# A change to a kernel

A Trainium2 kernel in raw Bass. Each change is traced through the code before it is run; then its result is given, and at the end why.

## The inputs

From the reference program:

~~~python
kernel_name = 'mk_seq_preln_d1_jaxref_r8_f59ed2'
_drawn_inputs = setup_inputs
def setup_inputs(seed: int=0):
    np.random.seed(seed)
    _w = jnp.asarray
    def _L0_attn_setup():
        import jax, jax.numpy as jnp
        import numpy as np
        NUM_HEADS = 16
        def _stablemax3_s(x):
            pos = 1.0 + x * (1.0 + 0.5 * x * (1.0 + x / 3.0))
            neg = 1.0 / (1.0 - x * (1.0 - 0.5 * x * (1.0 - x / 3.0)))
            return jnp.where(x >= 0, pos, neg)
        def stablemax3(logits, axis=-1):
            logits = logits - jnp.max(logits, axis=axis, keepdims=True)
            s = _stablemax3_s(logits)
            return s / jnp.sum(s, axis=axis, keepdims=True)
        key = jax.random.key(seed)
        k1, k2, k3 = jax.random.split(key, 3)
        B, S, D = (2, 256, 128)
        x = jax.random.normal(k1, (B, S, D), dtype=jnp.float32)
        w_qkv = jax.random.normal(k2, (3 * D, D), dtype=jnp.float32) * 0.02
        w_out = jax.random.normal(k3, (D, D), dtype=jnp.float32) * 0.02
        b_out = jnp.zeros((D,), dtype=jnp.float32)
        return {'x': x, 'w_qkv': w_qkv, 'w_out': w_out, 'b_out': b_out}
    _L0_attn_in = _L0_attn_setup()
    def _L0_ffn_setup():
        import jax, jax.numpy as jnp
        import numpy as np
        B, S, D, F, E, K = (4, 256, 128, 512, 4, 2)
        key = jax.random.key(seed)
        k = jax.random.split(key, 6)
        x = jax.random.normal(k[0], (B, S, D), jnp.float32)
        router_w = jax.random.normal(k[1], (D, E), jnp.float32) * D ** (-0.5)
        router_b = jnp.zeros((E,), jnp.float32)
        w1 = jax.random.normal(k[2], (E, D, F), jnp.float32) * 0.02
        w3 = jax.random.normal(k[3], (E, D, F), jnp.float32) * 0.02
        w2 = jax.random.normal(k[4], (E, F, D), jnp.float32) * 0.02
        return {'x': x, 'router_w': router_w, 'router_b': router_b, 'w1': w1, 'w3': w3, 'w2': w2}
    _L0_ffn_in = _L0_ffn_setup()
    _d = {'L0_attn_x': _L0_attn_in['x'], 'L0_attn_w_qkv': _L0_attn_in['w_qkv'], 'L0_attn_w_out': _L0_attn_in['w_out'], 'L0_attn_b_out': _L0_attn_in['b_out'], 'L0_ffn_router_w': _L0_ffn_in['router_w'], 'L0_ffn_router_b': _L0_ffn_in['router_b'], 'L0_ffn_w1': _L0_ffn_in['w1'], 'L0_ffn_w3': _L0_ffn_in['w3'], 'L0_ffn_w2': _L0_ffn_in['w2']}
    _x0 = _d['L0_attn_x']
    _d['L0_attn_x'] = jax.random.normal(jax.random.fold_in(jax.random.key(seed), 1), (32, 256, 128), dtype=_x0.dtype)
    del _x0
    return _d
def setup_inputs(seed=0):
    import zlib
    import numpy as np
    out = dict(_drawn_inputs(seed))
    spreads = {'L0_attn_b_out': (0.0, 0.1), 'L0_ffn_router_b': (0.0, 0.8)}
    factors = {'L0_attn_w_qkv': 8.0,
     'L0_attn_w_out': 8.0,
     'L0_ffn_router_w': 8.0,
     'L0_ffn_w1': 6.373,
     'L0_ffn_w3': 6.343,
     'L0_ffn_w2': 6.352}
    for name, (base, spread) in spreads.items():
        noise = np.random.default_rng([zlib.crc32(name.encode()), seed]).standard_normal(out[name].shape)
        drawn = base * np.exp(spread * noise) if base else spread * noise
        out[name] = jnp.asarray(drawn.astype(out[name].dtype))
    for name, factor in factors.items():
        out[name] = (out[name] * factor).astype(out[name].dtype)
    return out
~~~

## The kernel

This version passes the check below. Parts that the changes do not touch are left out, as marked.

~~~python
import concourse.bass as bass
from concourse import mybir
from contextlib import ExitStack
def attention_then_experts_kernel(nc: bass.Bass, x: bass.AP, w_qkv: bass.AP, w_out: bass.AP, b_out: bass.AP,
                                  router_w: bass.AP, router_b: bass.AP, w1: bass.AP, w3: bass.AP, w2: bass.AP,
                                  out: bass.AP):
    F32 = mybir.dt.float32
    F32R = mybir.dt.float32r
    ALU = mybir.AluOpType
    ACT = mybir.ActivationFunctionType
    AX = mybir.AxisListType
    B, S, D = x.shape
    E, _, F = w1.shape
    H = 16
    HD = D // H
    SCALE = float(HD) ** -0.5
    EPS = 1e-5
    C = S // 128
    G = H // 4
    FB = F // 128
    NB = E * FB
    U = G * C
    TILE = 32
    TERMS = 4
    HALF = 64
    MROW = 124
    STEP = HALF // HD
    GP = H // 2
    UP = NB // 2
    scratch = nc.dram_tensor("qk_scratch", [4, 128, S], F32).ap()
    gate_scratch = nc.dram_tensor("gate_scratch", [128, C * E], F32).ap()
    def row_to_all(ap, n):
        return bass.AP(ap.tensor, ap.offset, [[0, 128], [1, n]])
    ctx = ExitStack()
    with ctx:
        def sb(name, shape, dt=F32):
            return ctx.enter_context(nc.sbuf_tensor(name, shape, dt))
        def sem(name):
            return ctx.enter_context(nc.semaphore(name))
# ... lines 40 to 49 left out
        earlier = sb("earlier", [128, E, E])
        x_in = sb("x_in", [128, C, D])
        xn = sb("xn", [128, C, D])
        xn_T = sb("xn_T", [128, S])
# ... lines 54 to 106 left out
        sc = ctx.enter_context(nc.psum_tensor("sc", [128, 2, 4 * S], F32))
        banks = ctx.enter_context(nc.psum_tensor("banks", [128, 3, 2 * S], F32))
# ... lines 109 to 112 left out
        misc = ctx.enter_context(nc.psum_tensor("misc", [128, 512], F32))
# ... lines 114 to 117 left out
        def qk_out_of(m):
            return up_b if isinstance(m, int) and m == 1 else misc[:]
        low = banks[:, 0:2, :].rearrange("p a t -> p (a t)")
        def distance_buf(m, u):
            if isinstance(m, int) and 0 <= m < 2:
                return (sc[:, 0, :], sc[:, 1, :], (spare, low)[m])[u % 3]
            return sc[:, u % 2, :]
# ... lines 125 to 154 left out
        qk_out = sem("qk_out")
        qk_hi_ok = sem("qk_hi_ok")
        qk_ok = sem("qk_ok")
        v_full = sem("v_full")
        v_ok = sem("v_ok")
# ... lines 160 to 180 left out
        attnT_ok = sem("attnT_ok")
        res_full = sem("res_full")
# ... lines 183 to 207 left out
        TILED = 16 * 2 * TERMS
        STACKED = 16 * 12
        RANK = 2 + E.bit_length() - 1
        GATE = 4
        def no(i, off):
            return 2 * i + off
        def has(i, off):
            return not isinstance(i, int) or 0 <= no(i, off) < B
        def after(eng, s, count):
            if not isinstance(count, int) or count > 0:
                eng.wait_ge(s, count)
        def settled(n):
            return not isinstance(n, int) or n >= 2
        def pair_count(i, off, each):
            return (i + off // 2 + 1) * each
        def over_batches(eng, half_a, half_b):
            for n in range(-2, 4):
                half_a(n // 2, n % 2)
                half_b(n // 2, n % 2)
            with eng.Fori(2, B // 2 - 2) as i:
                for off in range(2):
                    half_a(i, off)
                    half_b(i, off)
            for n in range(B - 4, B):
                half_a(n // 2, n % 2)
                half_b(n // 2, n % 2)
        LATE = B - 2
        def late_set(m, u):
            if m == LATE:
                return late_sets[(0, 1, 2, 0, 1, 0, 1, 0)[u]]
            return late_sets[1 - u % 2]
        def late_used(m, u):
            v = UP * (m - LATE) + u
            return UP * LATE + (v - 1 if v >= 5 else v - 2)
        def late_expert(c, e):
            return sc[:, 1, 2 * S * c + D * e:2 * S * c + D * (e + 1)] if e < E - 1 else banks[:, 2, D * c:D * (c + 1)]
        def blank_stacks(eng, par):
            if par == 0:
                eng.wait_ge(xn_ok, 1)
            eng.memset(k_stack[par][:].bitcast(F32), 0.0).then_inc(blank[par], 1)
            eng.memset(q_pad[par][:].bitcast(F32), 0.0).then_inc(blank[par], 1)
        def tile_rows(tile, r):
            return tile[r::TERMS, :, :].bitcast(F32)
        def tile_part(part):
            return scratch[part].rearrange("(g e) t -> e g t", g=G)
        def stack_rows(stack, r):
            return stack[r::STEP, :, :].bitcast(F32)
        def stack_part(part):
            return scratch[part].rearrange("(g e) t -> e g t", g=GP)
        def pad_rows(pad, r, j):
            return pad[HALF * j + r:HALF * (j + 1):STEP, :, j, :].bitcast(F32)
        def pad_part(part, j):
            return scratch[part].rearrange("(g j d) t -> j d g t", g=GP, j=2)[j]
# ... lines 261 to 263 left out
            def other_weights():
                sp.dma_start(poly[:, 4, 0:3 * D].rearrange("p (s d) -> p s d", s=3),
                             w_qkv.rearrange("(s o) d -> o s d", s=3)).then_inc(ld_proj, 16)
                sp.dma_start(poly[:, 4, 3 * D:4 * D], w_out).then_inc(ld_proj, 16)
                sp.dma_start(b_out_all[:], row_to_all(b_out, D)).then_inc(ld_bias, 16)
                sp.dma_start(router_b_all[:], row_to_all(router_b, E)).then_inc(ld_bias, 16)
                sp.dma_start(rw[:], router_w).then_inc(ld_bias, 16)
            def value(v):
                if not isinstance(v, int):
                    sp.compute_val(v)
                return v
            def address(offset):
                value(offset)
                value(offset * 4)
                return offset
            def batch_at(t, offset):
                return bass.AP(t.tensor, offset, [[D, 128], [128 * D, C], [1, D]])
# ... lines 281 to 352 left out
            def drain():
                for m in (B - 2, B - 1):
                    sp.wait_ge(acc_ok, m + 1)
                    sp.dma_start(batch_at(out, m * S * D), y_acc[m % 2][:]).then_inc(stored[m % 2], 16)
# ... lines 357 to 361 left out
        def _(pool):
# ... lines 363 to 375 left out
            def gate_hidden(m, u):
                pool.wait_ge(hid_ok, UP * m + u + 1)
                h = hid[:, 2 * u:2 * u + 2, :].rearrange("p k (c t) -> p k c t", c=C)
                by_token = gate_all[:, :, :, 2 * u // FB].rearrange("p t c -> p c t")
                nc.gpsimd.tensor_tensor(h, h, by_token.unsqueeze(1).to_broadcast([128, 2, C, 128]),
                                        ALU.mult).then_inc(gated, 1)
            def low_weights(k, lo, hi):
                pool.wait_ge(w_hi_ok, k + 1)
                nc.gpsimd.tensor_tensor(lo[:].rearrange("p e f -> p (e f)"),
                                        hid[:, NB // 2 * k:NB // 2 * (k + 1), :].rearrange("p n t -> p (n t)"),
                                        hi[:].rearrange("p e f -> p (e f)").bitcast(F32),
                                        ALU.subtract).then_inc(split_ok, 1)
            def first_half(i, off):
                if has(i, off + 1) and not (isinstance(i, int) and no(i, off) == -1):
                    m = no(i, off) + 1
                    pool.wait_ge(qk_out, m)
                    after(pool, qk_stored, 16 * m)
                    nc.gpsimd.tensor_tensor(qk_split[:, 0, :], qk[:], zero[:].to_broadcast([128, 2 * S]),
# ... lines 394 to 415 left out
            def second_half(i, off):
                lo, hi = (0 if has(i, off - 1) else C), (2 * C if has(i, off + 2) else C)
                if lo < hi:
# ... lines 419 to 441 left out
                    nc.gpsimd.drain()
                    for t in range(lo, C if isinstance(i, int) and no(i, off) == -2 else hi):
                        dst, src = ((xn2[:, t, :], y_acc[(off - 1) % 2][:, t, :]) if t < C
                                    else (xn[:, t - C, :], x_in[:, t - C, :]))
                        ins = nc.gpsimd.tensor_scalar(dst, src, mean_var[:, t, 0:1], rstd[:, t:t + 1], ALU.subtract,
                                                      ALU.mult)
# ... lines 448 to 453 left out
                if has(i, off - 1):
# ... lines 455 to 460 left out
                    nc.gpsimd.tensor_tensor(xn2_lo[:], xn2_T[:], xn2_hi[:].bitcast(F32),
                                            ALU.subtract).then_inc(xn2_lo_ok, 1)
                    if settled(no(i, off)) and has(i, off + 2):
                        n = no(i, off)
                        pool.wait_ge(xnT_ok, n + 3)
                        after(pool, qk_full, n + 2)
                        nc.gpsimd.tensor_tensor(xn_split[:, 0, :], xn_T[:], zero[:].to_broadcast([128, S]),
                                                ALU.add).then_inc(xn_hi_ok, 1)
                        pool.wait_ge(xn_hi_ok, n - 1)
                        nc.gpsimd.tensor_tensor(xn_split[:, 1, :], xn_T[:], xn_split[:, 0, :].bitcast(F32),
                                                ALU.subtract).then_inc(xn_lo_ok, 1)
                    pool.wait_ge(compared, m + 1)
# ... lines 473 to 481 left out
                    while j:
                        pool.wait_ge(rank_step, RANK * m + step)
                        dst = above[:, :, :, 0:j] if j > 1 else rank[:].unsqueeze(3)
                        nc.gpsimd.tensor_tensor(dst, above[:, :, :, 0:j], above[:, :, :, j:2 * j],
                                                ALU.add).then_inc(rank_step, 1)
# ... lines 487 to 496 left out
            def drain():
# ... lines 498 to 516 left out
                                        above[:].rearrange("p c i j -> p (c i j)"),
                                        equal[:].rearrange("p c i j -> p (c i j)"), ALU.add).then_inc(rank_step, 1)
                j, step = E // 2, 2
                while j:
                    pool.wait_ge(rank_step, RANK * m + step)
                    dst = above[:, :, :, 0:j] if j > 1 else rank[:].unsqueeze(3)
                    nc.gpsimd.tensor_tensor(dst, above[:, :, :, 0:j], above[:, :, :, j:2 * j],
                                            ALU.add).then_inc(rank_step, 1)
                    j, step = j // 2, step + 1
            over_batches(pool, first_half, second_half)
            drain()
        @block.scalar
        def _(act):
            def first_half(i, off):
                n = no(i, off)
                if has(i, off - 2):
                    act.preload_act_table_set("silu_and_others")
                def square(u):
                    if not has(i, off):
                        return
                    k = U * n + u
                    act.wait_ge(w_full, k + 1)
                    after(act, poly_ok, k - 1 if u > 1 else k - u)
                    nc.scalar.activation(w_sq[:, u % 2, :], distance_buf(n, u),
                                         ACT.Square).then_inc(sq_ok, 1)
                def silu(u):
                    if not has(i, off - 2):
                        return
                    k = UP * (n - 2) + u
                    act.wait_ge(a_full, k + 1)
                    after(act, hid_ok, k - 1 if u > 1 else k - u)
                    nc.scalar.activation(silu_a[:, u % 2, :], up_a[:], ACT.Silu).then_inc(silu_ok, 1)
                silu(0)
                if isinstance(i, int) and n == -1:
                    act.wait_ge(qk_stored, 16)
                    for r, part in enumerate((0, 0, 2, 2)):
                        nc.scalar.dma_start(tile_rows(q_tile, r), tile_part(part)).then_inc(tiled, 16)
                    act.wait_ge(blank[0], 2)
                    for r, part in enumerate((1, 3, 1, 3)):
                        nc.scalar.dma_start(stack_rows(k_stack[0], r), stack_part(part)).then_inc(stacked[0], 16)
                def values_copied():
                    m, par = n + 1, (off + 1) % 2
                    if isinstance(i, int) and m < 2:
                        act.wait_ge(consts_v, 3 + 2 * par)
                    act.wait_ge(v_full, m + 1)
                    after(act, pv_full, G * (m - 1))
                    nc.scalar.copy(v_pad[par][:, :, :, 16:16 + HD],
                                   misc[:, 0:C * D].rearrange("p (c h d) -> p c h d", c=C, d=HD)).then_inc(v_ok, 1)
                def values_T_copied():
                    act.wait_ge(pv_full, G * n)
                    after(act, oq_full, n - 1)
                    nc.scalar.copy(o_T[:], pv).then_inc(o_ok, 1)
                def attention_T_copied():
                    m = n - 1
                    act.wait_ge(attnT_full, m + 1)
                    after(act, res_full, m)
                    nc.scalar.copy(attn_T[:], misc[:, 0:S]).then_inc(attnT_ok, 1)
                early = isinstance(i, int) and n == 1
                square(0)
                square(1)
                if settled(n):
                    if has(i, off + 1):
                        values_copied()
                    silu(1)
                    values_T_copied()
                    square(2)
                    silu(2)
                    square(3)
                    silu(3)
                    square(4)
                    silu(4)
                    square(5)
                    silu(5)
                    square(6)
                    attention_T_copied()
                    silu(6)
                    square(7)
                    silu(7)
                    return
                if early:
                    square(2)
                    square(3)
                    square(4)
                if has(i, off + 1):
                    values_copied()
                if has(i, off - 1):
                    values_T_copied()
                silu(1)
                if not early:
                    square(2)
                silu(2)
                if not early:
                    square(3)
                silu(3)
                if not early:
                    square(4)
                silu(4)
                square(5)
                if early:
                    square(6)
                if has(i, off - 1):
                    attention_T_copied()
                silu(5)
                if not early:
                    square(6)
                silu(6)
                square(7)
                silu(7)
            def second_half(i, off):
                n = no(i, off)
                if has(i, off - 2) or n == -2:
                    act.preload_act_table_set("natural_log_exp_and_others")
                def high_weights(k, hi):
                    nc.scalar.copy(hi[:].rearrange("p e f -> p (e f)"),
                                   hid[:, NB // 2 * k:NB // 2 * (k + 1), :].rearrange("p n t -> p (n t)")
                                   ).then_inc(w_hi_ok, 1)
                def log_of(g):
                    act.wait_ge(poly_ok, U * n + C * (g + 1))
                    nc.scalar.activation(poly[:, C * g:C * (g + 1), :], poly[:, C * g:C * (g + 1), :], ACT.Ln,
                                         bias=two[:]).then_inc(ln_ok, 1)
                def weights_of(g):
                    act.wait_ge(ln_ok, G * n + g + 1)
                    nc.scalar.activation(poly[:, C * g:C * (g + 1), :], poly[:, C * g:C * (g + 1), :], ACT.Exp,
                                         scale=-1.0).then_inc(p_ok, 1)
                if has(i, off):
                    log_of(0)
                if settled(n):
                    log_of(1)
                lo, hi = (0 if has(i, off - 1) else C), (2 * C if has(i, off + 2) else C)
                if lo < hi:
                    k = n + 2
# ... lines 648 to 653 left out
                if isinstance(i, int) and n == -1:
# ... lines 655 to 659 left out
                    act.wait_ge(xnT_full, 2)
                    nc.scalar.copy(xn_T[:], misc[:, S:2 * S]).then_inc(xnT_ok, 1)
                    act.wait_ge(ld_w1, 16)
                    high_weights(0, w1_hi)
                if settled(n):
                    log_of(2)
                    weights_of(0)
# ... lines 667 to 670 left out
                for g in range(G):
                    if settled(n):
                        break
                    if has(i, off) and g < G - 1:
# ... lines 675 to 685 left out
            def drain():
                def silu(m, u):
                    k = UP * m + u
                    act.wait_ge(a_full, k + 1)
                    after(act, hid_ok, k - 1 if u > 1 else k - u)
                    nc.scalar.activation(silu_a[:, u % 2, :], late_set(m, u)[0], ACT.Silu).then_inc(silu_ok, 1)
                m, k, s = B - 1, B + 2, slice(0, C)
# ... lines 693 to 723 left out
        def _(dve):
            nc.vector.memset(two[:], 2.0).then_inc(consts_v, 1)
            def projections():
                dve.wait_ge(wT_full, 1)
                by_part = misc[:].rearrange("p (s d) -> p s d", s=4)
                for part, factor in ((0, 1.0), (1, -SCALE), (2, 1.0), (3, 1.0)):
                    nc.vector.tensor_scalar(proj_T[:, part, :], by_part[:, part, :], factor, None,
                                            ALU.mult).then_inc(proj_ok, 1)
            def blank_values(par):
                nc.vector.memset(v_pad[par][:], 0.0).then_inc(consts_v, 1)
                dve.wait_ge(consts_v, 2 + 2 * par)
                nc.vector.memset(v_pad[par][:, :, :, 16 + HD], 1.0).then_inc(consts_v, 1)
            def input_statistics(m):
                dve.wait_ge(x_loaded, 16 * (m + 1))
                for c in range(C):
                    nc.vector.bn_stats(stats[:, C + c, :], x_in[:, c, :])
            def attention_added(i, off):
                n = no(i, off)
                m, par = n - 1, (off - 1) % 2
                dve.wait_ge(res_full, m + 1)
                dve.wait_ge(xres_ok, m + 1)
                after(dve, stored[par], pair_count(i, off - 3, 16))
                for c in range(C):
                    nc.vector.tensor_tensor(y_acc[par][:, c, :], misc[:, c * D:(c + 1) * D],
                                            x_resb[:, c, :], ALU.add).then_inc(y_ok, 1)
            def first_half(i, off):
                n = no(i, off)
                def hidden(u):
                    k = UP * (n - 2) + u
                    dve.wait_ge(b_full, k + 1)
                    dve.wait_ge(silu_ok, k + 1)
                    if u == 0:
                        after(dve, down_full, n - 2)
                    nc.vector.tensor_tensor(hid[:, 2 * u:2 * u + 2, :].rearrange("p a t -> p (a t)"),
                                            silu_a[:, u % 2, :], b_bank[u], ALU.mult).then_inc(hid_ok, 1)
                def polynomial(u):
                    k = U * n + u
                    dve.wait_ge(sq_ok, k + 1)
                    if u % C == 0:
                        after(dve, pv_full, G * (n - 1) + u // C + 1)
                    nc.vector.scalar_tensor_tensor(poly[:, u, :], w_sq[:, u % 2, :], 3.0,
                                                   distance_buf(n, u),
                                                   ALU.add, ALU.mult).then_inc(poly_ok, 1)
# ... lines 767 to 770 left out
                def normalized():
                    m = n - 1
                    by_head = misc[:].rearrange("p (a j b e) -> p a j b e", a=C * G // 2, j=4, e=16)
                    dve.wait_ge(oq_full, m + 1)
                    nc.vector.reciprocal(den_r[:], misc[:].rearrange("p (h e) -> p h e", e=16)[:, :, HD]).then_inc(den_ok, 1)
                    dve.wait_ge(den_ok, m + 1)
                    after(dve, attnT_full, m)
# ... lines 778 to 812 left out
            def second_half(i, off):
                n = no(i, off)
                def router_T():
                    m = n - 1
                    dve.wait_ge(xn2T_full, m + 1)
                    after(dve, xn2_lo_ok, m)
                    after(dve, lg_full, m)
                    nc.vector.tensor_copy(xn2_T[:], misc[:, 0:S]).then_inc(xn2_out, 1)
                lo, hi = (0 if has(i, off - 1) else C), (2 * C if has(i, off + 2) else C)
                def sums():
                    if has(i, off - 1):
                        dve.wait_ge(y_ok, C * n)
                    after(dve, xn_ok, min(n + 2, B) if isinstance(i, int) else n + 2)
                    after(dve, xn2_ok, n - 1)
                    for c in range(C if has(i, off - 1) else 0):
                        nc.vector.bn_stats(stats[:, c, :], y_acc[(off - 1) % 2][:, c, :])
                def means():
                    nc.vector.drain()
                    for s in range(lo, hi):
                        last = nc.vector.bn_aggr(mean_var[:, s, :], stats[:, s, :])
                    last.then_inc(agg_ok, 1)
                def statistics():
                    if lo < hi:
                        sums()
                        means()
                def scores_max(u):
                    dve.wait_ge(s_full, U * (n + 1) + u + 1)
                    by_row = mx[:].rearrange("p (g j) c -> p j c g", j=2)
                    nc.vector.tensor_reduce(by_row[:, :, :, u], score_buf[u].rearrange("p (j c t) -> p j c t", j=2, c=C),
                                            AX.X, ALU.min, negate=True).then_inc(s_used, 1)
                def queries_and_keys_copied():
                    m = n + 2
                    dve.wait_ge(qk_full, m + 1)
                    if isinstance(i, int) and m == 0:
                        nc.vector.tensor_copy(qk_split[:, 0, :], misc[:]).then_inc(qk_hi_ok, 1)
                        dve.wait_ge(qk_hi_ok, 1)
                        nc.vector.tensor_tensor(qk_split[:, 1, :], misc[:], qk_split[:, 0, :].bitcast(F32),
                                                ALU.subtract).then_inc(qk_ok, 1)
                        return
                    after(dve, qk_ok, m)
                    nc.vector.tensor_copy(qk[:], qk_out_of(m)).then_inc(qk_out, 1)
                def queries_T():
                    m = n + 2
                    dve.wait_ge(xnT_full, m + 1)
                    after(dve, v_full, m)
                    nc.vector.tensor_copy(xn_T[:], misc[:, S:2 * S]).then_inc(xnT_ok, 1)
                def experts_added():
                    m, par = n - 2, off % 2
                    dve.wait_ge(down_full, m + 1)
                    nc.vector.tensor_tensor(y_acc[par][:], up_b[:, 0:C * D].rearrange("p (c d) -> p c d", c=C), y_acc[par][:], ALU.add).then_inc(acc_ok, 1)
                def biased_logits():
                    m = n - 1
                    dve.wait_ge(lg_full, m + 1)
                    after(dve, gates_ok, GATE * m)
                    for c in range(C):
                        last = nc.vector.tensor_tensor(logits[:, c, :], router_out[:, c, :], router_b_all[:],
                                                       ALU.add)
                    last.then_inc(lg_ok, 1)
                def shifted_logits():
                    m = n - 1
                    dve.wait_ge(lg_ok, m + 1)
                    nc.vector.tensor_reduce(top_l[:], logits[:], AX.X, ALU.max).then_inc(top_ok, 1)
                    dve.wait_ge(top_ok, m + 1)
                    after(dve, exp_ok, m)
                    nc.vector.tensor_tensor(shifted[:], logits[:], top_l[:].unsqueeze(2).to_broadcast([128, C, E]),
                                            ALU.subtract).then_inc(shift_ok, 1)
                def maxima_out():
                    m = n + 1
                    dve.wait_ge(mT_full, m + 1)
                    after(dve, m_stacked[off % 2], pair_count(i, off, 16))
                    nc.vector.tensor_scalar(m_split[:], misc[0:64, 0:128], 1.0, None, ALU.add).then_inc(mx_hi_ok, 1)
                    dve.wait_ge(mx_hi_ok, m + 1)
                    nc.vector.scalar_tensor_tensor(m_split[32:64, :], misc[32:64, 0:128], 1.0,
                                                   m_split[32:64, :].bitcast(F32), ALU.add, ALU.subtract).then_inc(m_ok, 1)
                def compare():
                    for c in range(C):
                        l_j = logits[:, c, :].unsqueeze(1).to_broadcast([128, E, E])
                        l_i = logits[:, c, :].unsqueeze(2).to_broadcast([128, E, E])
                        nc.vector.tensor_tensor(above[:, c], l_j, l_i, ALU.is_gt)
                        last = nc.vector.tensor_tensor(equal[:, c], l_j, l_i, ALU.is_equal)
                    last.then_inc(compared, 1)
# ... lines 894 to 977 left out
            def drain():
                m, k, par = B - 1, B + 2, (B - 1) % 2
                def hidden(b, u):
                    dve.wait_ge(b_full, UP * b + u + 1)
                    dve.wait_ge(silu_ok, UP * b + u + 1)
                    if b == LATE:
                        dve.wait_ge(down_full, LATE)
                    else:
                        dve.wait_ge(late_down, 2 * u // FB + 1)
                    nc.vector.tensor_tensor(hid[:, 2 * u:2 * u + 2, :].rearrange("p a t -> p (a t)"),
                                            silu_a[:, u % 2, :], late_set(b, u)[1], ALU.mult).then_inc(hid_ok, 1)
                def normalized():
                    by_head = misc[:].rearrange("p (a j b e) -> p a j b e", a=C * G // 2, j=4, e=16)
                    dve.wait_ge(oq_full, B)
                    nc.vector.reciprocal(den_r[:], misc[:].rearrange("p (h e) -> p h e", e=16)[:, :, HD]).then_inc(den_ok, 1)
                    dve.wait_ge(den_ok, B)
                    dve.wait_ge(attnT_full, B - 1)
# ... lines 995 to 1001 left out
                def attention_added():
                    dve.wait_ge(res_full, B)
                    dve.wait_ge(xres_ok, B)
                    dve.wait_ge(stored[par], 16 * (B // 2 - 1))
                    for c in range(C):
                        nc.vector.tensor_tensor(y_acc[par][:, c, :], misc[:, c * D:(c + 1) * D],
                                                x_resb[:, c, :], ALU.add).then_inc(y_ok, 1)
                def statistics():
                    dve.wait_ge(y_ok, C * B)
                    dve.wait_ge(xn2_ok, m)
                    for c in range(C):
                        nc.vector.bn_stats(stats[:, c, :], y_acc[par][:, c, :])
                    nc.vector.drain()
                    for c in range(C):
                        last = nc.vector.bn_aggr(mean_var[:, c, :], stats[:, c, :])
                    last.then_inc(agg_ok, 1)
                def normalized_sum():
                    dve.wait_ge(rstd_ok, k + 1)
                    dve.wait_ge(agg_ok, k + 1)
                    dve.wait_ge(xn2T_full, m)
                    for c in range(C):
                        last = nc.vector.tensor_scalar(xn2[:, c, :], y_acc[par][:, c, :], mean_var[:, c, 0:1],
                                                       rstd[:, c:c + 1], ALU.subtract, ALU.mult)
                    last.then_inc(xn2_ok, 1)
                def up_operand():
                    dve.wait_ge(xn2T_full, B)
                    nc.vector.tensor_copy(q_tile[:, 0, :], misc[:, 0:S]).then_inc(xn2_hi_ok, 1)
                    dve.wait_ge(xn2_hi_ok, B)
                    nc.vector.tensor_tensor(q_tile[:, 1, :], misc[:, 0:S], q_tile[:, 0, :].bitcast(F32),
                                            ALU.subtract).then_inc(xn2_lo_ok, 1)
                    dve.wait_ge(xn2_lo_ok, m)
                    dve.wait_ge(lg_full, m)
                    nc.vector.tensor_copy(xn2_T[:], misc[:, 0:S]).then_inc(xn2_out, 1)
# ... lines 1035 to 1052 left out
                def chosen_gates():
                    dve.wait_ge(rank_step, RANK * B)
                    dve.wait_ge(exp_ok, B)
                    nc.vector.scalar_tensor_tensor(chosen[:], rank[:], 1.5, exp_l[:], ALU.is_lt, ALU.mult).then_inc(gates_ok, 1)
                    dve.wait_ge(gates_ok, GATE * m + 1)
                    nc.vector.tensor_reduce(chosen_sum[:], chosen[:], AX.X, ALU.add).then_inc(gates_ok, 1)
                    dve.wait_ge(gates_ok, GATE * m + 2)
                    nc.vector.reciprocal(chosen_r[:], chosen_sum[:]).then_inc(gates_ok, 1)
                    dve.wait_ge(gates_ok, GATE * m + 3)
                    dve.wait_ge(gates_out, 16 * (m - 1))
                    nc.vector.tensor_tensor(gates[par][:], chosen[:],
                                            chosen_r[:].unsqueeze(2).to_broadcast([128, C, E]), ALU.mult).then_inc(gates_ok, 1)
                def expert_added(b, e):
# ... lines 1066 to 1070 left out
                    for c in range(C):
                        if e > 0:
                            dve.wait_ge(summed, at - C + c + 1)
                        op = nc.vector.scalar_tensor_tensor(y_acc[b % 2][:, c, :], late_expert(c, e),
                                                            gates[b % 2][:, c, e:e + 1], y_acc[b % 2][:, c, :],
                                                            ALU.mult, ALU.add)
                        op.then_inc(acc_ok if (c, e) == (C - 1, E - 1) else summed, 1)
                normalized()
                hidden(LATE, 0)
# ... lines 1080 to 1103 left out
            drain()
        @block.tensor
        def _(pe):
            pe.wait_ge(ident_ok, 1)
            pe.wait_ge(ld_proj, 16 * 2)
            for s in range(4):
                last = nc.tensor.transpose(misc[:, s * D:(s + 1) * D], poly[:, 4, s * D:(s + 1) * D], ident[:])
            last.then_inc(wT_full, 1)
            pe.wait_ge(proj_ok, 4)
            def spare_products(dst, count):
                for _ in range(count):
                    nc.tensor.matmul(dst[:, 0:128], ident[:], ident[:], start=True, stop=True)
            def exact(dst, lhs, rhs):
                terms = ((0, 0), (0, 1), (1, 0))
                for k, (a, b) in enumerate(terms):
                    last = nc.tensor.matmul(dst, lhs[a], rhs[b], start=(k == 0), stop=(k == len(terms) - 1))
                return last
            def weighted_values(i, off, g):
                n, par = no(i, off), off % 2
                pe.wait_ge(p_ok, G * n + g + 1)
                if g == 0:
                    pe.wait_ge(v_ok, n + 1)
                    after(pe, o_ok, n)
                    if has(i, off - 2):
                        pe.wait_ge(hid_ok, UP * (n - 1))
                    if has(i, off + 1):
                        pe.wait_ge(s_used, U * (n + 1) + 6)
                first = 16 - 16 * (g % 2)
                for c in range(C):
                    for j in range(4):
                        at = (2 * c + j % 2) * S
                        last = nc.tensor.matmul(pv[32 * j:32 * j + 32, g // 2, :],
                                                v_pad[par][:, c, 4 * g + j, first:first + 32],
                                                poly[:, 2 * g + j // 2, at:at + S], start=(g % 2 == 0 and c == 0),
                                                stop=(g % 2 == 1 and c == C - 1))
                last.then_inc(pv_full, 1)
            def up(u, dst, hi, lo, full, operand=(xn2_hi[:], xn2_lo[:])):
                for half in range(2):
                    e, f = divmod(2 * u + half, FB)
                    fs = slice(f * 128, (f + 1) * 128)
                    last = exact(dst[:, half * S:(half + 1) * S], (hi[:, e, fs], lo[:, e, fs]), operand)
                last.then_inc(full, 1)
            def up_a_unit(i, off, u):
                m = no(i, off)
                after(pe, silu_ok, UP * m + u)
                if u == 0:
                    pe.wait_ge(xn2_lo_ok, m + 1)
                up(u, up_a, w1_hi, w1_lo, a_full)
            def up_b_unit(i, off, u):
                m = no(i, off)
                if u < 3:
                    after(pe, hid_ok, UP * m + u)
                elif u == 3:
                    pe.wait_ge(o_ok, min(m + 2, B) if isinstance(i, int) else m + 2)
                else:
                    pe.wait_ge(hid_ok, UP * m + u - 1)
                if u == 0:
                    after(pe, acc_ok, m)
                    pe.wait_ge(lg_ok, m + 1)
                up(u, b_bank[u], w3_hi, w3_lo, b_full)
            def late_operand(m):
                return (xn2_hi[:], xn2_lo[:]) if m == LATE else (q_tile[:, 0, :], q_tile[:, 1, :])
            def late_up_a(m, u):
                if m == LATE and u < 3:
                    pe.wait_ge(poly_ok, U * B)
                else:
                    pe.wait_ge(silu_ok, late_used(m, u))
                if u == 0:
                    pe.wait_ge(xn2_lo_ok, m + 1)
                up(u, late_set(m, u)[0], w1_hi, w1_lo, a_full, late_operand(m))
            def late_up_b(m, u):
                if m > LATE or u > 2:
                    pe.wait_ge(hid_ok, late_used(m, u))
                up(u, late_set(m, u)[1], w3_hi, w3_lo, b_full, late_operand(m))
            def distances(i, off, u):
                m, par = no(i, off), off % 2
                if u == 0:
                    pe.wait_ge(s_used, U * (m + 1))
                    pe.wait_ge(stacked[par], pair_count(i, off, STACKED))
                    pe.wait_ge(m_stacked[par], pair_count(i, off, 16))
                    if isinstance(i, int) and 0 <= m < 2:
                        pe.wait_ge(ones_in[par], 16)
                elif isinstance(i, int) and m < 2:
                    if u > 2:
                        pe.wait_ge(poly_ok, U * m + u - 2)
                elif u > 1:
                    pe.wait_ge(poly_ok, U * m + u - 1)
                dst = distance_buf(m, u)
                for c in range(C):
                    last = nc.tensor.matmul(dst[:, 2 * c * S:2 * (c + 1) * S], k_stack[par][:, u, c * 128:(c + 1) * 128],
                                            q_pad[par][:, u, :, :].rearrange("p j t -> p (j t)"), start=True, stop=True)
                last.then_inc(w_full, 1)
            def first_half(i, off):
                n = no(i, off)
                def ups(u):
                    if has(i, off - 2):
                        up_a_unit(i, off - 2, u)
                        up_b_unit(i, off - 2, u)
                def distance(u):
                    if has(i, off):
                        distances(i, off, u)
                def values():
                    if not has(i, off + 1):
                        return
                    m = n + 1
                    if isinstance(i, int) and m == 0:
                        pe.wait_ge(qk_ok, 1)
                    else:
                        pe.wait_ge(qk_out, m)
                    for c in range(C):
                        last = nc.tensor.matmul(misc[:, c * D:(c + 1) * D], xn_T[:, c * 128:(c + 1) * 128],
                                                proj_T[:, 2, :], start=True, stop=True)
                    last.then_inc(v_full, 1)
                def spares(count):
                    if isinstance(i, int) and 0 <= n <= 1:
                        spare_products(up_b if n == 0 else banks[:, 2, :], count)
                def values_T():
                    if not has(i, off - 1):
                        return
                    m = n - 1
                    pe.wait_ge(o_ok, m + 1)
                    if has(i, off + 1):
                        pe.wait_ge(v_ok, n + 2)
                    else:
                        pe.wait_ge(xn2_out, m)
                        if has(i, off):
                            pe.wait_ge(m_ok, n + 1)
                    for c in range(C):
                        for a in range(G // 2):
                            at = (c * G // 2 + a) * 128
                            last = nc.tensor.transpose(misc[:, at:at + 128], o_T[:, a, c * 128:(c + 1) * 128], ident[:])
                    last.then_inc(oq_full, 1)
                def attention_T():
                    if not has(i, off - 1):
                        return
                    m = n - 1
                    pe.wait_ge(attn_ok, m + 1)
                    for c in range(C):
                        last = nc.tensor.transpose(misc[:, c * 128:(c + 1) * 128], attn[:, c, :], ident[:])
                    last.then_inc(attnT_full, 1)
                def output_projection():
                    if not has(i, off - 1):
                        return
                    m = n - 1
                    pe.wait_ge(attnT_ok, m + 1)
                    for c in range(C):
                        last = nc.tensor.matmul(misc[:, c * D:(c + 1) * D], attn_T[:, c * 128:(c + 1) * 128],
                                                proj_T[:, 3, :], start=True, stop=True)
                    last.then_inc(res_full, 1)
                if settled(n):
                    values()
                    distance(0)
                    distance(1)
                    weighted_values(i, off - 1, 3)
                    ups(1)
                    distance(2)
                    up_a_unit(i, off - 2, 2)
                    distance(3)
                    up_b_unit(i, off - 2, 2)
                    up_a_unit(i, off - 2, 3)
                    distance(4)
                    values_T()
                    up_a_unit(i, off - 2, 4)
                    distance(5)
                    up_b_unit(i, off - 2, 3)
                    up_b_unit(i, off - 2, 4)
                    up_a_unit(i, off - 2, 5)
                    distance(6)
                    attention_T()
                    up_a_unit(i, off - 2, 6)
                    distance(7)
                    up_b_unit(i, off - 2, 5)
                    up_a_unit(i, off - 2, 7)
                    up_b_unit(i, off - 2, 6)
                    up_b_unit(i, off - 2, 7)
                    output_projection()
                    return
                distance(0)
                distance(1)
                values()
                if isinstance(i, int) and n == 1:
                    distance(2)
                    weighted_values(i, off - 1, 1)
                    distance(3)
                    weighted_values(i, off - 1, 2)
                    distance(4)
                    weighted_values(i, off - 1, 3)
                    distance(5)
                    values_T()
                    distance(6)
                    spares(2)
                    distance(7)
                    attention_T()
                    spares(2)
                    output_projection()
                    spares(12)
                    return
                if has(i, off - 1):
                    weighted_values(i, off - 1, 3)
                ups(1)
                distance(2)
                ups(2)
                values_T()
                spares(2)
                distance(3)
                ups(3)
                spares(2)
                distance(4)
                ups(4)
                spares(2)
                distance(5)
                attention_T()
# ... lines 1316 to 1324 left out
                if has(i, off - 2):
                    up_a_unit(i, off - 2, 7)
                    up_b_unit(i, off - 2, 6)
                    up_b_unit(i, off - 2, 7)
            def second_half(i, off):
                n = no(i, off)
# ... lines 1331 to 1333 left out
                def scores(g):
                    m, par = n + 1, (off + 1) % 2
                    if g == 0:
                        after(pe, poly_ok, U * m)
                        pe.wait_ge(tiled, TILED * (m + 1))
                    else:
                        if g == 1 and has(i, off - 2):
                            pe.wait_ge(hid_ok, UP * (n - 1))
# ... lines 1342 to 1344 left out
                    for c in range(C):
                        for h in range(4):
                            rows, at = slice(TILE * h, TILE * (h + 1)), (C * (h % 2) + c) * S
                            op = nc.tensor.matmul(score_buf[2 * g + h // 2][:, at:at + S],
                                                  q_tile[rows, g, c * 128:(c + 1) * 128],
                                                  k_tile[rows, g, :], start=True, stop=True)
                            if c == C - 1 and h % 2:
                                op.then_inc(s_full, 1)
                def down(c, e):
# ... lines 1354 to 1362 left out
                    for f in range(FB):
                        last = nc.tensor.matmul(up_b[:, c * D:(c + 1) * D], hid[:, FB * e + f, c * 128:(c + 1) * 128],
                                                w2_sb[:, FB * e + f, :], start=(e == 0 and f == 0),
                                                stop=(e == E - 1 and f == FB - 1))
                    if e == E - 1 and c == C - 1:
                        last.then_inc(down_full, 1)
                def score(g):
                    if has(i, off + 1):
                        scores(g)
                def router_operand():
                    m = n - 1
                    pe.wait_ge(xn2_ok, m + 1)
                    pe.wait_ge(y_ok, C * (m + 1))
                    for c in range(C):
                        last = nc.tensor.transpose(misc[:, c * 128:(c + 1) * 128], xn2[:, c, :], ident[:])
                    last.then_inc(xn2T_full, 1)
                def queries_operand():
                    m = n + 2
                    pe.wait_ge(xn_ok, m + 1)
                    after(pe, v_ok, m)
                    if has(i, off - 1):
                        pe.wait_ge(xn2_out, n)
                    for c in range(C):
                        last = nc.tensor.transpose(misc[:, S + c * 128:S + (c + 1) * 128], xn[:, c, :], ident[:])
                    last.then_inc(xnT_full, 1)
                def router_logits():
                    m = n - 1
                    pe.wait_ge(xn2_out, m + 1)
                    after(pe, acc_ok, m)
                    for c in range(C):
                        cs = slice(c * 128, (c + 1) * 128)
                        last = nc.tensor.matmul(router_out[:, c, :], xn2_T[:, cs], rw[:], start=True, stop=True)
                    last.then_inc(lg_full, 1)
                def maxima_T():
                    pe.wait_ge(s_used, U * (n + 2))
                    if has(i, off - 1):
                        pe.wait_ge(xn2_out, n)
                    if settled(n) and has(i, off + 2):
                        pe.wait_ge(xnT_ok, n + 3)
                    for part in range(2):
                        last = nc.tensor.matmul(misc[32 * part:32 * (part + 1), 0:128],
                                                   mx[:].rearrange("p h c -> p (h c)"), ident[:], start=True, stop=True)
                    last.then_inc(mT_full, 1)
# ... lines 1406 to 1511 left out
            def drain():
                m = B - 1
                def ups(b, u):
                    late_up_a(b, u)
                    late_up_b(b, u)
                def down(b, e):
                    pe.wait_ge(hid_ok, UP * b + FB // 2 * (e + 1) + (1 if b == LATE and e == 0 else 0))
                    if b == LATE and e == E - 1:
                        pe.wait_ge(lg_ok, B)
# ... lines 1521 to 1577 left out
_INS = ['L0_attn_x', 'L0_attn_w_qkv', 'L0_attn_w_out', 'L0_attn_b_out', 'L0_ffn_router_w', 'L0_ffn_router_b',
        'L0_ffn_w1', 'L0_ffn_w3', 'L0_ffn_w2']
_OUTS = [((32, 256, 128), 'float32')]
def kernel(**inputs):
# ... lines 1582 to 1587 left out
    for name in _INS:
        a = _np.ascontiguousarray(inputs[name])
        arrays[f"in_{name}_dram"] = a
        args.append(nc.dram_tensor(f"in_{name}_dram", a.shape, _mybir.dt.from_np(a.dtype), kind="ExternalInput").ap())
    for i, (shape, dtype) in enumerate(_OUTS):
        dt = _mybir.dt.from_np(_np.dtype(dtype))
        args.append(nc.dram_tensor(f"out_{i}_dram", shape, dt, kind="ExternalOutput").ap())
# ... lines 1595 to 1599 left out
~~~

## The check

Each version is built for the chip and then run in the instruction-level simulator with its race detector on. The run must end, and the outputs must be finite and agree with the reference within bounds. A version can fail by a data race, a semaphore race, a deadlock, NaN or inf, wrong values, a read of memory that it has not written, or a refusal by the build. The simulator fills memory that was never written with NaN and refuses most reads of bytes that still belong to an earlier tile. The race detector takes semaphore waits and drains, with what follows from them, as order. Queue order serves between TensorE's matmuls and transposes, except in the row-tile case below; on another engine it does not order a compute instruction's write after an earlier compute instruction's read, whatever the distance. It also counts as data races, when nothing orders them, two engines on one PSUM bank and 32-partition quadrant, reads included; two matmuls from different row tiles of one tiling mode into one bank and quadrant; and two Pool instructions in which different Q7 cores both read or both write the same 16 partitions, the cores being counted from each operand's start partition. A wait on an engine's compute instruction covers its earlier compute instructions. Most reads of SBUF or PSUM bytes last written under another tensor's name are refused, padding included.

## Change 1, to the kernel above

~~~diff
--- before.py
+++ after.py
@@ -556,12 +556,13 @@
                         nc.scalar.dma_start(stack_rows(k_stack[0], r), stack_part(part)).then_inc(stacked[0], 16)
                 def values_copied():
                     m, par = n + 1, (off + 1) % 2
+                    at = C * D if settled(n) else 0
                     if isinstance(i, int) and m < 2:
                         act.wait_ge(consts_v, 3 + 2 * par)
                     act.wait_ge(v_full, m + 1)
                     after(act, pv_full, G * (m - 1))
                     nc.scalar.copy(v_pad[par][:, :, :, 16:16 + HD],
-                                   misc[:, 0:C * D].rearrange("p (c h d) -> p c h d", c=C, d=HD)).then_inc(v_ok, 1)
+                                   misc[:, at:at + C * D].rearrange("p (c h d) -> p c h d", c=C, d=HD)).then_inc(v_ok, 1)
                 def values_T_copied():
                     act.wait_ge(pv_full, G * n)
                     after(act, oq_full, n - 1)
@@ -575,8 +576,6 @@
                 square(0)
                 square(1)
                 if settled(n):
-                    if has(i, off + 1):
-                        values_copied()
                     silu(1)
                     values_T_copied()
                     square(2)
@@ -589,6 +588,8 @@
                     silu(5)
                     square(6)
                     attention_T_copied()
+                    if has(i, off + 1):
+                        values_copied()
                     silu(6)
                     square(7)
                     silu(7)
@@ -1210,8 +1211,9 @@
                         pe.wait_ge(qk_ok, 1)
                     else:
                         pe.wait_ge(qk_out, m)
-                    for c in range(C):
-                        last = nc.tensor.matmul(misc[:, c * D:(c + 1) * D], xn_T[:, c * 128:(c + 1) * 128],
+                    at = C * D if settled(n) else 0
+                    for c in range(C):
+                        last = nc.tensor.matmul(misc[:, at + c * D:at + (c + 1) * D], xn_T[:, c * 128:(c + 1) * 128],
                                                 proj_T[:, 2, :], start=True, stop=True)
                     last.then_inc(v_full, 1)
                 def spares(count):
@@ -1223,7 +1225,7 @@
                     m = n - 1
                     pe.wait_ge(o_ok, m + 1)
                     if has(i, off + 1):
-                        pe.wait_ge(v_ok, n + 2)
+                        pe.wait_ge(qk_out, n + 1) if settled(n) else pe.wait_ge(v_ok, n + 2)
                     else:
                         pe.wait_ge(xn2_out, m)
                         if has(i, off):
@@ -1246,12 +1248,13 @@
                         return
                     m = n - 1
                     pe.wait_ge(attnT_ok, m + 1)
+                    if settled(n) and has(i, off + 1):
+                        pe.wait_ge(v_ok, n + 2)
                     for c in range(C):
                         last = nc.tensor.matmul(misc[:, c * D:(c + 1) * D], attn_T[:, c * 128:(c + 1) * 128],
                                                 proj_T[:, 3, :], start=True, stop=True)
                     last.then_inc(res_full, 1)
                 if settled(n):
-                    values()
                     distance(0)
                     distance(1)
                     weighted_values(i, off - 1, 3)
@@ -1264,12 +1267,13 @@
                     distance(4)
                     values_T()
                     up_a_unit(i, off - 2, 4)
+                    up_b_unit(i, off - 2, 3)
                     distance(5)
-                    up_b_unit(i, off - 2, 3)
                     up_b_unit(i, off - 2, 4)
                     up_a_unit(i, off - 2, 5)
                     distance(6)
                     attention_T()
+                    values()
                     up_a_unit(i, off - 2, 6)
                     distance(7)
                     up_b_unit(i, off - 2, 5)
~~~

### Trace

1. Hunks in order.
 - ACT `values_copied`: reads `misc[:, at:at + C * D]`, with at = C*D = 256 when settled and 0 otherwise. It touches `v_pad`, `v_full`, `v_ok`, `pv_full`.
 - ACT settled list: `values_copied()` leaves the place after `square(1)` and goes after `attention_T_copied()`.
 - PE `values`: writes columns 256:512 of `misc` when settled.
 - PE `values_T`: waits `qk_out` n+1 in place of `v_ok` n+2 when settled.
 - PE `output_projection`: gains a wait on `v_ok` n+2.
 - PE settled list: `values()` moves from the head to after `attention_T()`. `up_b_unit(.., 3)` moves ahead of `distance(5)`.

2. Shapes: S=256, D=128, C=2, G=4. `misc` is [128, 512] F32, so 2048 bytes a partition. With `sc` (8 KiB) and `banks` (6 KiB) the total is 16 KiB, exactly the eight banks. `misc` is therefore one whole bank, and both of its 256-column halves share that bank in all four quadrants. Index bounds: 256+256=512, which fits. A matmul into PSUM and a ScalarE read of PSUM remain legal.

3. Does `values_T` lose an order it needs on the bank? It writes all 512 columns (at = 0, 128, 256, 384). Take n=2. Before, it waited for `v_ok` 4, and through `values` for `qk_out` 3. Now it waits `qk_out` 3 directly. `queries_and_keys_copied` at second half n=1 has m=3. Since m=0 returns without a `qk_out` increment, m=1, 2, 3 bring the count to 3, so the DVE read of the whole bank is finished. `values` is not in the bank at that point, so the dropped `v_ok` has nothing to protect there. Closed by `pe.wait_ge(qk_out, n + 1)`.

4. Is `values` safe against the DVE reading `values_T`'s output? `normalized` reads `misc` after `oq_full`, and the attention it produces leads to `attn_ok`, which `attention_T` awaits with `pe.wait_ge(attn_ok, m + 1)`. PE reaches `values` after that wait. The increment of `attn_ok` lies in lines left out, so only the visible chain is relied on.

5. Is `values` safe against ACT's `attention_T_copied`? For n=2, m=1, PE runs:
 - `attention_T`: waits `attn_ok` 2, transposes into `misc[:, 0:256]`, and its last transpose raises `attnT_full` to 2.
 - `values`: `pe.wait_ge(qk_out, m)` with m=3, already met by step 3, then two matmuls into `misc[:, 256:384]` and `misc[:, 384:512]`, raising `v_full` to 4.

 ACT runs `act.wait_ge(attnT_full, m + 1)` (2), then `nc.scalar.copy(attn_T[:], misc[:, 0:S])`, raising `attnT_ok`. The columns are disjoint but the bank and quadrants are the same.

6. Could something order that pair? Copy before matmuls: PE would have to await `attnT_ok` 2 ahead of `values`. Its only printed wait of that kind is in `output_projection`, after `up_b_unit(.., 7)`. Matmuls before copy: ACT would have to await `v_full` 4 ahead of the copy, yet that wait sits in `values_copied`, one instruction later. The `attnT_full` increment is on the transpose before `values`, so it covers only earlier PE work. ACT's preceding `square(6)` waits on `w_full` from `distance(6)`, also earlier. Nothing orders them. The Trainium skill's PSUM page says TensorE writing against ScalarE reading one bank and quadrant at once raises a collision even with disjoint columns, and that guarding must go by bank and quadrant. The same pair recurs at n=3, for every loop trip, and at n=28, 29 and 30 where `has(i, off + 1)` holds. At n=31 `values` returns.

7. Remaining places. Does the ring of waits close into a deadlock at n=2? ACT's `values_copied` needs `v_full` 4 from `values`, whose wait is old. `up_a_unit(.., 6)` needs silus 0 to 5, issued before `square(6)`. `output_projection` needs `v_ok` 4, and `silu(6)`, `silu(7)` follow that copy in ACT order without feeding `values`. `up_b_unit(.., 3)` needs `o_ok` 2, from `values_T_copied`, which ACT issues before `square(2)`; this is met by then. No visible cycle.

8. Is `xn_T` overwritten before the late `values`? `queries_T` waits `after(dve, v_full, m)` with m=n+2, which covers these matmuls. `output_projection` is guarded by both `attnT_ok` and `v_ok`, so its own bank use is ordered after both copies.

9. Weighing: step 5's pair is unordered on every schedule at the first settled batch, n=2, and no printed line forces a hang first. A bank conflict between the PE `values` matmuls and the ACT attention copy is forecast, reported as a data race.

Verdict before the run: it fails with a data race (chance of passing: 4 in 100).

### Result

The version failed with a data race.

~~~text
PsumBankConflict: PSUM bank conflict (core 0): Activation READ(misc) and the earlier PE WRITE(misc) both use PSUM bank 7, partitions 0-31, and nothing orders them: the earlier instruction is PE instruction #446 and engine Activation is only synchronized with PE instructions through #444.
Prior Instruction I-4263 :  PE Matmult out=[dt.float32@misc_set+384:[[512, 128], [1, 128]]] in=[dt.float32@proj_T_set+256:[[512, 128], [1, 128]], dt.float32@xn_T_set+128:[[256, 128], [1, 128]]] start_tensor_calc=True stop_tensor_calc=True tile_size=(128, 128) tile_position=(0, 0)  update:S[v_full]++1
Current Instruction I-1448 : ACT TensorCopy wait:S[res_full]>=1 out=[dt.float32@attn_T_set:[[256, 128], [1, 256]]] in=[dt.float32@misc_set:[[512, 128], [1, 256]]]  update:S[attnT_ok]++1
~~~

## Trying a fix

Step 6 found it: PE #446, the second `values` matmul at `misc`+384, and ACT's `attn_T` copy share bank 7, while ACT is synchronized only through #444. PE must await `attnT_ok` n before `values`; an ACT wait on `v_full` would also work but holds back the copy.

~~~diff
--- before.py
+++ after.py
@@ -1213,4 +1213,6 @@
                         pe.wait_ge(qk_out, m)
                     at = C * D if settled(n) else 0
+                    if settled(n):
+                        pe.wait_ge(attnT_ok, n)
                     for c in range(C):
                         last = nc.tensor.matmul(misc[:, at + c * D:at + (c + 1) * D], xn_T[:, c * 128:(c + 1) * 128],
~~~

At n=2 PE awaits `attnT_ok` 2, which the copy for m=1 raises, so the `values` matmuls follow that read. The copy needs `attnT_full` 2, the previous `res_full` and work before `square(6)`; its distances and ups are issued before `values`, so no visible ring of waits closes. The next `attnT_ok` increment follows a later `attention_T`. What remains is an order hidden in left-out lines, especially around `attn_ok` and the banks of `b_bank`; that risk looks small. Chance of passing: 88 in 100.

The patched version passed the check.

The run confirms that ordering the attention copy before `values` removes the conflict, with no hang; the patched version was not run on a chip. It cures the fault and keeps every move of the change. It gives up the overlap of those matmuls with ACT's copy.

## Why change 1 failed

The deciding rule, in the message and on the Trainium skill's PSUM page, is bank and quadrant, not address. In the first kernel `values()` stood at the head of PE's settled list, before `attention_T()`, so the attention copy's wait on `attnT_full` covered its matmuls as well. `values_copied()` stood near the head of ACT's list, so its `act.wait_ge(v_full, m + 1)` also put that copy after them. The change moved both calls behind their attention counterparts, and neither wait orders the pair any longer. On a chip, overlap raises `PSUM_COLLISION` and the read mostly returns wrong data, so the fault is not one of the check alone.

The trace in hindsight. Step 6 decided it, on the shared bank of step 2 and the batch n = 2 of step 5; these steps hold.

Step 4 rested on left-out lines for `attn_ok`. Step 7 left deadlock at "No visible cycle". The patched version, which keeps the moves and adds a wait on PE, settles both points for the check and agrees with steps 3 and 8. No second fault showed.

To carry over. When a matmul group moves behind another whose result a second engine copies out of the same PSUM bank and 32-partition quadrants, check that the copy waits for the later group too, or that the group waits for the copy; disjoint columns do not separate them.
